# Perceiver layer: causal cross-attention, linear attention and block-quantised gated feed-forward

A Trainium2 kernel in raw Bass, and a series of changes to it. Each change is traced through the code, then its result is given.

The kernel handles T tiles of 128 rows, two batch entries of 64 rows each, through three stages: softmax cross-attention (`x_`), linear attention with feature maps (`l_`) and a quantised gated feed-forward (`f_`). PE, Activation, Vector and Pool each run `body(x, l, f)` on three neighbouring tiles at once, with two bodies before and two after a `Fori` loop, so the stages form a software pipeline. PE does the matmuls and transposes into the PSUM tensors `XA`, `XS`, `LF`, `LA`, `FG` and `FU`; Activation and Vector evacuate them to SBUF, Pool computes the reciprocal square roots and `kblk`, and Sync loads and stores. Each event has its own semaphore; those of the stages are raised once per tile, and a consumer of tile `t`'s result waits for `t + 1`. The softmax shift is split into three bf16 parts in `nm`, transposed, and added to the scores in PSUM through `sel`.

## The inputs

The reference program's inputs, by name, type and shape:

~~~text
x: float32 [32, 64, 128]
ctx_1024: float32 [32, 1601, 128]
L0_xattn_Wq: float32 [128, 128]
L0_xattn_bq: float32 [128]
L0_xattn_Wk: float32 [128, 128]
L0_xattn_bk: float32 [128]
L0_xattn_Wv: float32 [128, 128]
L0_xattn_bv: float32 [128]
L0_xattn_Wo: float32 [128, 128]
L0_xattn_bo: float32 [128]
L0_attn_W_qkv: float32 [384, 128]
L0_attn_proj: float32 [16, 8, 128]
L0_attn_W_out: float32 [128, 128]
L0_attn_b_out: float32 [128]
L0_ffn_w_gate: float32 [352, 128]
L0_ffn_w_up: float32 [352, 128]
L0_ffn_w_down: float32 [128, 352]
~~~

## The kernel

This version passes the check below.

~~~python
from contextlib import ExitStack
from types import SimpleNamespace
import concourse.bass as bass
from concourse import mybir
F32 = mybir.dt.float32
BF16 = mybir.dt.bfloat16
U32 = mybir.dt.uint32
ALU = mybir.AluOpType
ACT = mybir.ActivationFunctionType
AX = mybir.AxisListType.X
P = 128
EPS = 1e-5
MASKED = -1e38
EXPONENT = 0x7F800000
BLOCK = 16
SIXTH = 1.0 / 6.0
NUDGE = 1.0 + 2.0 ** -22
FLOOR = 1e-12
ROUNDER = 1.5 * 2.0 ** 22
EVENTS = """
x_loaded0 x_loaded c_loaded0 c_loaded w_loaded b_loaded proj_zero proj_loaded ident_zero ident_made
mask_made sel_made hm_made ones_made wcat_zero fw_loaded vb_made va_made
wT_psum wT_ready fw_absmax fw_scale fw_nscale fw_rscale fw_y fw_exp fw_rounder fw_t fw_q fw_quant fwT_psum fwT_ready
x_stats x_mv x_var x_rstd x_norm x_ctx x_inT_psum x_inT x_qkv_psum x_qT x_kT x_v0 x_v1 x_kblk x_s_psum x_negmax
x_nm1 x_nr1 x_nm2 x_nm3 x_nmT_psum x_nmT x_shifted x_p x_pT_psum x_pT_a x_pT_v x_o_psum x_ro x_on x_onT_psum
x_onT x_out_psum x_outb x_done
l_stats l_mv l_var l_rstd l_norm l_inT_psum l_inT l_qkv_psum l_qkT l_v0 l_v1
l_fk0 l_fk1 l_fk2 l_fk3 l_ek0 l_ek1 l_ek2 l_ek3 l_pk0 l_pk1 l_pk2 l_pk3
l_fq0 l_fq1 l_fq2 l_fq3 l_eq0 l_eq1 l_eq2 l_eq3 l_pq0 l_pq1 l_pq2 l_pq3
l_kvT_psum l_kvT l_kv_psum l_kv l_oT_psum l_oT l_o_psum l_z0 l_z1 l_rz l_a0 l_a1 l_anT_psum l_anT l_out_psum
l_outb l_done
f_stats f_mv f_var f_rstd f_norm f_absmax f_scale f_nscale f_rscale f_y f_exp f_rounder f_t f_q f_xq
f_xqT_psum f_xqT f_gate_psum f_up_psum f_tanh f_silu f_h f_habsmax f_hscale f_hnscale f_hrscale f_hy f_hexp f_hrounder f_ht
f_hq0 f_hq f_hqT_psum f_hqT f_out_psum f_done f_stored
""".split()
def perceiver(nc, x, ctx_in, Wq, bq, Wk, bk, Wv, bv, Wo, bo, W_qkv, proj, W_out, b_out, w_gate, w_up, w_down, out):
    B, S, D = x.shape
    H, HD, F = proj.shape
    INNER = w_gate.shape[0]
    T = B * S // P
    HP = H // 2
    EXTRA = HD + 1
    SCALE = float(HD) ** -0.5
    GB, DB = D // BLOCK, INNER // BLOCK
    CH = 4
    REST = INNER - 2 * P
    WCAT = 6 * D + INNER
    assert S == 64 and D == P and H * HD == P and F == P and 2 * P < INNER <= 3 * P
    with ExitStack() as stack:
        def sb(name, shape, dt=F32):
            return stack.enter_context(nc.sbuf_tensor(name, shape, dt))
        def ps(name, shape, dt=F32):
            return stack.enter_context(nc.psum_tensor(name, shape, dt))
        s = SimpleNamespace(**{n: stack.enter_context(nc.semaphore(n)) for n in EVENTS})
        xall = sb("xall", [P, T, D])
        call = sb("call", [P, T, D])
        oall = sb("oall", [P, T, D])
        ident = sb("ident", [P, P])
        identb = sb("identb", [P, P], BF16)
        maskb = sb("maskb", [P, 8, S], BF16)
        sel = sb("sel", [3 * H, H, S], BF16)
        hm = sb("hm", [P, H])
        ones_row = sb("ones_row", [1, 512], BF16)
        mone = sb("mone", [P, 1])
        epst = sb("epst", [P, 2])
        w_sb = sb("w_sb", [P, 4, D])
        wqkv_in = sb("wqkv_in", [P, 3, D])
        wout_in = sb("wout_in", [P, D])
        wqkvT = sb("wqkvT", [P, 4, D])
        projb = sb("projb", [P, H, F])
        bcol = sb("bcol", [P, 2])
        brow = sb("brow", [P, 3, D])
        wcat = sb("wcat", [P, WCAT])
        wy = sb("wy", [P, WCAT])
        we = sb("we", [P, WCAT])
        wsc = sb("wsc", [P, 4, WCAT // BLOCK])
        fwT = sb("fwT", [P, 2, 3 * D])
        dwT = sb("dwT", [P, 3, D])
        count = sb("count", [P, 1])
        xst = sb("xst", [P, 6])
        xmv = sb("xmv", [P, 2])
        xrs = sb("xrs", [P, 2])
        xn = sb("xn", [P, D])
        cin = sb("cin", [P, D])
        inT = sb("inT", [P, 2, P])
        ctxTT = sb("ctxTT", [P, 2, 2, S])
        qT = sb("qT", [P, P])
        kT = sb("kT", [P, P])
        vb = sb("vb", [P, 2, HP, 2 * EXTRA])
        kblk = sb("kblk", [P, 2, H, S])
        negmax = sb("negmax", [P, H])
        negres = sb("negres", [P, H])
        nm = sb("nm", [P, 3, H], BF16)
        nmT = sb("nmT", [3 * H, P], BF16)
        prob = sb("prob", [P, H * S])
        probT = sb("probT", [P, HP, P])
        xro = sb("xro", [P, H])
        xon = sb("xon", [P, D])
        xonT = sb("xonT", [P, P])
        xob = sb("xob", [P, D])
        lst = sb("lst", [P, 6])
        lmv = sb("lmv", [P, 2])
        lrs = sb("lrs", [P, 2])
        ln = sb("ln", [P, D])
        lnT = sb("lnT", [P, P])
        qkT = sb("qkT", [P, 2, P])
        va = sb("va", [P, H, 32])
        ebuf = sb("ebuf", [P, 2, 512])
        kp = sb("kp", [P, H, F])
        qp = sb("qp", [P, H, P])
        kvT = sb("kvT", [P, 512])
        kv = sb("kv", [P, H, 32])
        loT = sb("loT", [P, 512])
        lz = sb("lz", [P, H])
        lrz = sb("lrz", [P, H])
        lan = sb("lan", [P, D])
        lanT = sb("lanT", [P, P])
        lob = sb("lob", [P, D])
        fst = sb("fst", [P, 6])
        fmv = sb("fmv", [P, 2])
        frs = sb("frs", [P, 2])
        fn = sb("fn", [P, D])
        fsc = sb("fsc", [P, 4, GB])
        fy = sb("fy", [P, D])
        fe = sb("fe", [P, D])
        fxq = sb("fxq", [P, D])
        fxT = sb("fxT", [P, P])
        fth = sb("fth", [P, INNER])
        fh = sb("fh", [P, INNER])
        hsc = sb("hsc", [P, 4, DB])
        hy = sb("hy", [P, INNER])
        he = sb("he", [P, INNER])
        hq = sb("hq", [P, INNER])
        hqT = sb("hqT", [P, 3, P])
        XA = ps("XA", [P, 512])
        XS = ps("XS", [P, 1024])
        LF = ps("LF", [P, 2, 512])
        LA = ps("LA", [P, 512])
        FG = ps("FG", [P, 512])
        FU = ps("FU", [P, 512])
        x_v = x.rearrange("(t b) s d -> (b s) t d", b=2)
        out_v = out.rearrange("(t b) s d -> (b s) t d", b=2)
        c_v = ctx_in.rearrange("(t b) s d -> b s t d", b=2)
        block = stack.enter_context(nc.Block())
        @block.sync
        def _(sp):
            sp.dma_start(xall[:, 0, :], x_v[:, 0, :]).then_inc(s.x_loaded0, 16)
            for b in range(2):
                sp.dma_start(call[S * b:S * b + S, 0, :], c_v[b, 0:S, 0, :]).then_inc(s.c_loaded0, 16)
            for n, w in enumerate((Wq, Wk, Wv, Wo)):
                sp.dma_start(w_sb[:, n, :], w).then_inc(s.w_loaded, 16)
            sp.dma_start(bcol[:, 0:1], bq.rearrange("(p a) -> p a", a=1)).then_inc(s.b_loaded, 16)
            sp.dma_start(bcol[:, 1:2], bk.rearrange("(p a) -> p a", a=1)).then_inc(s.b_loaded, 16)
            for n, b in enumerate((bv, bo, b_out)):
                sp.dma_start(brow[:, n, :], b.rearrange("(a n) -> a n", a=1)
                             .to_broadcast([P, D])).then_inc(s.b_loaded, 16)
            sp.dma_start(wqkv_in[:, :, :], W_qkv.rearrange("(c p) k -> p c k", p=P)).then_inc(s.w_loaded, 16)
            sp.dma_start(wout_in[:, :], W_out).then_inc(s.w_loaded, 16)
            sp.dma_start(xall[:, 1:T, :], x_v[:, 1:T, :]).then_inc(s.x_loaded, 16)
            for b in range(2):
                sp.dma_start(call[S * b:S * b + S, 1:T, :], c_v[b, 0:S, 1:T, :]).then_inc(s.c_loaded, 16)
            with sp.Fori(0, T) as t:
                sp.wait_ge(s.f_done, t + 1)
                sp.dma_start(out_v[:, t, :], oall[:, t, :]).then_inc(s.f_stored, 16)
            sp.wait_ge(s.f_stored, 16 * T)
        @block.gpsimd
        def _(pool):
            pool.memset(ident[:, :], 0.0).then_inc(s.ident_zero, 1)
            pool.memset(identb[:, :], 0.0).then_inc(s.ident_zero, 1)
            pool.memset(hm[:, :], 1.0).then_inc(s.ident_zero, 1)
            pool.memset(maskb[:, :, :], 0.0).then_inc(s.ident_zero, 1)
            pool.memset(sel[:, :, :], 0.0).then_inc(s.ident_zero, 1)
            pool.memset(epst[:, 0:1], EPS).then_inc(s.ident_zero, 1)
            pool.memset(epst[:, 1:2], -0.5).then_inc(s.ident_zero, 1)
            pool.memset(ones_row[:, :], 1.0).then_inc(s.ones_made, 1)
            pool.wait_ge(s.ident_zero, 7)
            for m in (ident, identb):
                pool.affine_select(out=m[:, :], in_=m[:, :], compare_op=ALU.not_equal, fill=1.0, base=0,
                                   pattern=[[-1, P]], channel_multiplier=1).then_inc(s.ident_made, 1)
            pool.affine_select(out=hm[:, :], in_=hm[:, :], compare_op=ALU.is_ge, fill=0.0, base=0,
                               pattern=[[-HD, H]], channel_multiplier=1).then_inc(s.hm_made, 1)
            pool.wait_ge(s.hm_made, 1)
            pool.affine_select(out=hm[:, :], in_=hm[:, :], compare_op=ALU.is_ge, fill=0.0, base=HD - 1,
                               pattern=[[HD, H]], channel_multiplier=-1).then_inc(s.hm_made, 1)
            for b in range(2):
                pool.wait_ge(s.hm_made, 2)
                if b:
                    pool.wait_ge(s.mask_made, b)
                m = maskb[S * b:S * b + S, :, :]
                pool.affine_select(out=m, in_=m, compare_op=ALU.is_ge, fill=MASKED, base=0,
                                   pattern=[[0, 8], [-1, S]], channel_multiplier=1).then_inc(s.mask_made, 1)
            pool.wait_ge(s.mask_made, 2)
            for part in range(3):
                if part:
                    pool.wait_ge(s.sel_made, part)
                pool.affine_select(out=sel[:, :, :], in_=sel[:, :, :], compare_op=ALU.not_equal, fill=1.0,
                                   base=-H * part, pattern=[[-1, H], [0, S]],
                                   channel_multiplier=1).then_inc(s.sel_made, 1)
            pool.wait_ge(s.sel_made, 3)
            pool.memset(vb[:, :, :, :], 0.0).then_inc(s.vb_made, 1)
            pool.memset(va[:, :, :], 0.0).then_inc(s.va_made, 1)
            pool.wait_ge(s.vb_made, 1)
            pool.wait_ge(s.va_made, 1)
            for b in range(2):
                half = slice(S * b, S * b + S)
                col = EXTRA * b + HD
                if b:
                    pool.wait_ge(s.vb_made, 2)
                    pool.wait_ge(s.va_made, 2)
                pool.memset(vb[half, :, :, col:col + 1], 1.0).then_inc(s.vb_made, 1)
                pool.memset(va[half, :, col:col + 1], 1.0).then_inc(s.va_made, 1)
            pool.wait_ge(s.vb_made, 3)
            pool.wait_ge(s.va_made, 3)
            pool.memset(projb[:, :, :], 0.0).then_inc(s.proj_zero, 1)
            pool.memset(wcat[:, :], 0.0).then_inc(s.wcat_zero, 1)
            pool.wait_ge(s.proj_zero, 1)
            for h in range(H):
                pool.dma_start(projb[HD * h:HD * h + HD, h, :], proj[h]).then_inc(s.proj_loaded, 16)
            pool.wait_ge(s.wcat_zero, 1)
            for n, w in enumerate((w_gate, w_up)):
                at = 3 * D * n
                pool.dma_start(wcat[:, at:at + 2 * D].rearrange("p (c k) -> p c k", c=2),
                               w[0:2 * P, :].rearrange("(c p) k -> p c k", p=P)).then_inc(s.fw_loaded, 16)
                pool.dma_start(wcat[0:REST, at + 2 * D:at + 3 * D], w[2 * P:INNER, :]).then_inc(s.fw_loaded, 16)
            pool.dma_start(wcat[:, 6 * D:WCAT], w_down).then_inc(s.fw_loaded, 16)
            def rstd(t, mv_ready, mv, var_ready, rs, rstd_ready):
                pool.wait_ge(mv_ready, t + 1)
                pool.tensor_tensor(rs[:, 0:1], mv[:, 1:2], epst[:, 0:1], ALU.add).then_inc(var_ready, 1)
                pool.wait_ge(var_ready, t + 1)
                pool.tensor_tensor(rs[:, 1:2], rs[:, 0:1], epst[:, 1:2], ALU.pow).then_inc(rstd_ready, 1)
            def x_rstd(t):
                rstd(t, s.x_mv, xmv, s.x_var, xrs, s.x_rstd)
            def l_rstd(t):
                rstd(t, s.l_mv, lmv, s.l_var, lrs, s.l_rstd)
            def f_rstd(t):
                rstd(t, s.f_mv, fmv, s.f_var, frs, s.f_rstd)
            def x_ctx(t):
                pool.wait_ge(s.x_inT_psum, t)
                pool.tensor_copy(cin[:, :], call[:, t, :]).then_inc(s.x_ctx, 1)
            def x_kblk(t):
                pool.wait_ge(s.x_kT, t + 1)
                pool.wait_ge(s.x_s_psum, t)
                for b in range(2):
                    last = pool.tensor_tensor(
                        kblk[:, b, :, :], kT[:, S * b:S * b + S].unsqueeze(1).to_broadcast([P, H, S]),
                        hm[:, :].unsqueeze(2).to_broadcast([P, H, S]), ALU.mult)
                last.then_inc(s.x_kblk, 1)
            def body(x, l, f):
                if x is not None:
                    x_ctx(x)
                    x_rstd(x)
                if l is not None:
                    l_rstd(l)
                if f is not None:
                    f_rstd(f)
                if x is not None:
                    x_kblk(x)
            pool.wait_ge(s.hm_made, 2)
            pool.wait_ge(s.c_loaded0, 32)
            body(0, None, None)
            pool.wait_ge(s.c_loaded, 32)
            body(1, 0, None)
            with pool.Fori(2, T) as i:
                body(i, i - 1, i - 2)
            body(None, T - 1, T - 2)
            body(None, None, T - 1)
        @block.tensor
        def _(pe):
            def weights():
                pe.wait_ge(s.ident_made, 2)
                pe.wait_ge(s.w_loaded, 16 * 6)
                for n in range(3):
                    pe.transpose(LA[:, P * n:P * n + P], wqkv_in[:, n, :], ident[:, :])
                pe.transpose(LA[:, 3 * P:4 * P], wout_in[:, :], ident[:, :]).then_inc(s.wT_psum, 1)
            def ffn_weights():
                pe.wait_ge(s.fw_quant, 1)
                for n, bank in enumerate((FG, FU)):
                    for c in range(3):
                        rows = P if c < 2 else REST
                        last = pe.transpose(bank[:, P * c:P * c + rows],
                                            wcat[0:rows, 3 * D * n + D * c:3 * D * n + D * c + D],
                                            ident[0:rows, 0:rows])
                last.then_inc(s.fwT_psum, 1)
                pe.wait_ge(s.fwT_ready, 1)
                for c in range(3):
                    cols = P if c < 2 else REST
                    last = pe.transpose(FG[0:cols, P * c:P * c + P],
                                        wcat[:, 6 * D + P * c:6 * D + P * c + cols], ident[:, :])
                last.then_inc(s.fwT_psum, 1)
            def x_inT(t):
                pe.wait_ge(s.x_norm, t + 1)
                pe.wait_ge(s.x_ctx, t + 1)
                pe.wait_ge(s.x_outb, t)
                pe.transpose(XA[:, 0:P], xn[:, :], ident[:, :])
                pe.transpose(XA[:, P:2 * P], cin[:, :], ident[:, :]).then_inc(s.x_inT_psum, 1)
            def x_qkv(t):
                pe.wait_ge(s.x_inT, t + 1)
                pe.matmul(XA[:, 0:P], w_sb[:, 0, :], inT[:, 0, :], start=True, stop=True)
                pe.matmul(XA[:, P:2 * P], w_sb[:, 1, :], inT[:, 1, :], start=True, stop=True)
                for b in range(2):
                    last = pe.matmul(XS[:, P * b:P * b + P],
                                     ctxTT[:, b, :, :].rearrange("p o k -> p (o k)"),
                                     w_sb[:, 2, :], start=True, stop=True)
                last.then_inc(s.x_qkv_psum, 1)
            def x_scores(t):
                pe.wait_ge(s.x_qT, t + 1)
                pe.wait_ge(s.x_kblk, t + 1)
                pe.wait_ge(s.x_v1, t + 1)
                for g in range(2):
                    for b in range(2):
                        pe.matmul(XS[S * b:S * b + S, 512 * g:512 * g + 512], qT[:, S * b:S * b + S],
                                  kblk[:, b, 8 * g:8 * g + 8, :], start=True, stop=False)
                    last = pe.matmul(XS[:, 512 * g:512 * g + 512], identb[:, :], maskb[:, :, :],
                                     start=False, stop=True)
                last.then_inc(s.x_s_psum, 1)
            def x_negmax(t):
                pe.wait_ge(s.x_nm3, t + 1)
                pe.matmul(XA[0:3 * H, 0:P], nm[:, :, :].rearrange("p a h -> p (a h)"), identb[:, :], start=True,
                          stop=True).then_inc(s.x_nmT_psum, 1)
            def x_shift(t):
                pe.wait_ge(s.x_nmT, t + 1)
                for g in range(2):
                    last = pe.matmul(XS[:, 512 * g:512 * g + 512], nmT[:, :], sel[:, 8 * g:8 * g + 8, :],
                                     start=False, stop=True, skip_group_check=True)
                last.then_inc(s.x_shifted, 1)
            def x_probT(t):
                pe.wait_ge(s.x_p, t + 1)
                for hp in range(HP):
                    last = pe.transpose(XS[:, P * hp:P * hp + P], prob[:, P * hp:P * hp + P], ident[:, :])
                last.then_inc(s.x_pT_psum, 1)
            def x_pv(t):
                pe.wait_ge(s.x_pT_a, t + 1)
                pe.wait_ge(s.x_pT_v, t + 1)
                for hp in range(HP):
                    for b in range(2):
                        last = pe.matmul(XA[S * b:S * b + S, 2 * EXTRA * hp:2 * EXTRA * (hp + 1)],
                                         probT[:, hp, S * b:S * b + S], vb[:, b, hp, :], start=True, stop=True)
                last.then_inc(s.x_o_psum, 1)
            def x_onT(t):
                pe.wait_ge(s.x_on, t + 1)
                pe.transpose(XA[:, 0:P], xon[:, :], ident[:, :]).then_inc(s.x_onT_psum, 1)
            def x_out(t):
                pe.wait_ge(s.x_onT, t + 1)
                pe.matmul(XA[:, 0:D], xonT[:, :], w_sb[:, 3, :], start=True, stop=True).then_inc(s.x_out_psum, 1)
            def l_inT(t):
                pe.wait_ge(s.l_norm, t + 1)
                pe.wait_ge(s.l_outb, t)
                pe.transpose(LA[:, 0:P], ln[:, :], ident[:, :]).then_inc(s.l_inT_psum, 1)
            def l_qkv(t):
                pe.wait_ge(s.l_inT, t + 1)
                pe.wait_ge(s.l_pq3, t)
                for n in range(2):
                    pe.matmul(LA[:, P * n:P * n + P], wqkvT[:, n, :], lnT[:, :], start=True, stop=True)
                pe.matmul(LF[:, 1, 0:P], lnT[:, :], wqkvT[:, 2, :], start=True, stop=True).then_inc(s.l_qkv_psum, 1)
            def l_feature_k(t, c):
                if c == 0:
                    pe.wait_ge(s.l_qkT, t + 1)
                    pe.wait_ge(s.l_v1, t + 1)
                else:
                    if c >= 2:
                        pe.wait_ge((s.l_pk0, s.l_pk1)[c - 2], t + 1)
                pe.matmul(LF[:, c % 2, :], ones_row[:, 0:P], ones_row[:, :], start=True, stop=False)
                pe.matmul(LF[:, c % 2, :], qkT[:, 1, :], projb[:, CH * c:CH * c + CH, :], start=False,
                          stop=True).then_inc((s.l_fk0, s.l_fk1, s.l_fk2, s.l_fk3)[c], 1)
            def l_feature_q(t, c):
                pe.wait_ge((s.l_pk2, s.l_pk3, s.l_pq0, s.l_pq1)[c], t + 1)
                pe.matmul(LF[:, c % 2, :], ones_row[:, 0:P], ones_row[:, :], start=True, stop=True)
                for j in range(CH):
                    last = pe.matmul(LF[:, c % 2, P * j:P * j + P], projb[:, CH * c + j, :], qkT[:, 0, :],
                                     start=False, stop=True, skip_group_check=True)
                last.then_inc((s.l_fq0, s.l_fq1, s.l_fq2, s.l_fq3)[c], 1)
            def l_kvT(t):
                pe.wait_ge(s.l_pk3, t + 1)
                for h in range(H):
                    j, a = h % 4, h // 4
                    last = pe.matmul(LA[32 * j:32 * j + 32, P * a:P * a + P], va[:, h, :], kp[:, h, :],
                                     start=True, stop=True)
                last.then_inc(s.l_kvT_psum, 1)
            def l_kv(t):
                pe.wait_ge(s.l_kvT, t + 1)
                for a in range(4):
                    last = pe.transpose(LA[:, P * a:P * a + P], kvT[:, P * a:P * a + P], ident[:, :])
                last.then_inc(s.l_kv_psum, 1)
            def l_oT(t):
                pe.wait_ge(s.l_kv, t + 1)
                pe.wait_ge(s.l_pq3, t + 1)
                for h in range(H):
                    j, a = h % 4, h // 4
                    last = pe.matmul(LA[32 * j:32 * j + 32, P * a:P * a + P], kv[:, h, :], qp[:, h, :],
                                     start=True, stop=True)
                last.then_inc(s.l_oT_psum, 1)
            def l_o(t):
                pe.wait_ge(s.l_oT, t + 1)
                for a in range(4):
                    last = pe.transpose(LA[:, P * a:P * a + P], loT[:, P * a:P * a + P], ident[:, :])
                last.then_inc(s.l_o_psum, 1)
            def l_anT(t):
                pe.wait_ge(s.l_a1, t + 1)
                pe.wait_ge(s.l_a0, t + 1)
                pe.transpose(LA[:, 0:P], lan[:, :], ident[:, :]).then_inc(s.l_anT_psum, 1)
            def l_out(t):
                pe.wait_ge(s.l_anT, t + 1)
                pe.matmul(LA[:, 0:D], lanT[:, :], wqkvT[:, 3, :], start=True, stop=True).then_inc(s.l_out_psum, 1)
            def f_xqT(t):
                pe.wait_ge(s.f_xq, t + 1)
                pe.wait_ge(s.f_hqT, t)
                pe.transpose(FG[:, 0:P], fxq[:, :], ident[:, :]).then_inc(s.f_xqT_psum, 1)
            def f_gate_up(t):
                pe.wait_ge(s.f_xqT, t + 1)
                pe.wait_ge(s.f_done, t)
                pe.matmul(FG[:, 0:INNER], fxT[:, :], fwT[:, 0, 0:INNER], start=True, stop=True).then_inc(s.f_gate_psum, 1)
                pe.matmul(FU[:, 0:INNER], fxT[:, :], fwT[:, 1, 0:INNER], start=True, stop=True).then_inc(s.f_up_psum, 1)
            def f_hqT(t):
                pe.wait_ge(s.f_hq, t + 1)
                for c in range(3):
                    cols = P if c < 2 else REST
                    last = pe.transpose(FG[0:cols, P * c:P * c + P], hq[:, P * c:P * c + cols], ident[:, :])
                last.then_inc(s.f_hqT_psum, 1)
            def f_down(t):
                pe.wait_ge(s.f_hqT, t + 1)
                for c in range(3):
                    rows = P if c < 2 else REST
                    last = pe.matmul(FU[:, 0:D], hqT[0:rows, c, :], dwT[0:rows, c, :], start=(c == 0), stop=(c == 2))
                last.then_inc(s.f_out_psum, 1)
            def body(x, l, f):
                if x is not None:
                    x_inT(x)
                if l is not None:
                    l_inT(l)
                if f is not None:
                    f_xqT(f)
                if x is not None:
                    x_qkv(x)
                if l is not None:
                    l_qkv(l)
                    l_feature_k(l, 0)
                if f is not None:
                    f_gate_up(f)
                if l is not None:
                    l_feature_k(l, 1)
                if x is not None:
                    x_scores(x)
                if l is not None:
                    l_feature_k(l, 2)
                    l_feature_k(l, 3)
                if x is not None:
                    x_negmax(x)
                if l is not None:
                    l_feature_q(l, 0)
                if x is not None:
                    x_shift(x)
                if l is not None:
                    l_kvT(l)
                    l_feature_q(l, 1)
                if x is not None:
                    x_probT(x)
                if l is not None:
                    l_kv(l)
                    l_feature_q(l, 2)
                if f is not None:
                    f_hqT(f)
                if x is not None:
                    x_pv(x)
                if l is not None:
                    l_feature_q(l, 3)
                if f is not None:
                    f_down(f)
                if l is not None:
                    l_oT(l)
                if x is not None:
                    x_onT(x)
                if l is not None:
                    l_o(l)
                if x is not None:
                    x_out(x)
                if l is not None:
                    l_anT(l)
                    l_out(l)
            weights()
            pe.wait_ge(s.mask_made, 2)
            pe.wait_ge(s.sel_made, 3)
            pe.wait_ge(s.vb_made, 3)
            body(0, None, None)
            pe.wait_ge(s.wT_ready, 1)
            pe.wait_ge(s.ones_made, 1)
            pe.wait_ge(s.va_made, 3)
            pe.wait_ge(s.proj_loaded, 16 * H)
            body(1, 0, None)
            ffn_weights()
            pe.wait_ge(s.fwT_ready, 2)
            with pe.Fori(2, T) as i:
                body(i, i - 1, i - 2)
            body(None, T - 1, T - 2)
            body(None, None, T - 1)
        @block.scalar
        def _(act):
            def x_inT(t):
                act.wait_ge(s.x_inT_psum, t + 1)
                act.activation(inT[:, :, :], XA[:, 0:2 * P], ACT.Copy)
                act.activation(ctxTT[:, :, :, :], XA[:, P:2 * P].rearrange("p (b k) -> p b k", b=2)
                               .unsqueeze(2).to_broadcast([P, 2, 2, S]), ACT.Copy).then_inc(s.x_inT, 1)
            def x_qkT(t):
                act.wait_ge(s.x_qkv_psum, t + 1)
                act.activation(qT[:, :], XA[:, 0:P], ACT.Identity, bias=bcol[:, 0:1]).then_inc(s.x_qT, 1)
                act.wait_ge(s.x_kblk, t)
                act.activation(kT[:, :], XA[:, P:2 * P], ACT.Identity, bias=bcol[:, 1:2]).then_inc(s.x_kT, 1)
            def x_nmT(t):
                act.wait_ge(s.x_nmT_psum, t + 1)
                act.activation(nmT[:, :], XA[0:3 * H, 0:P], ACT.Copy).then_inc(s.x_nmT, 1)
            def x_exp(t):
                act.wait_ge(s.x_shifted, t + 1)
                act.activation(prob[:, :], XS[:, :], ACT.Exp, scale=SCALE).then_inc(s.x_p, 1)
            def x_pT(t):
                act.wait_ge(s.x_pT_psum, t + 1)
                act.wait_ge(s.x_o_psum, t)
                act.activation(probT[:, 0:HP // 2, :], XS[:, 0:512], ACT.Copy).then_inc(s.x_pT_a, 1)
            def x_onT(t):
                act.wait_ge(s.x_onT_psum, t + 1)
                act.activation(xonT[:, :], XA[:, 0:P], ACT.Copy).then_inc(s.x_onT, 1)
            def l_inT(t):
                act.wait_ge(s.l_inT_psum, t + 1)
                act.activation(lnT[:, :], LA[:, 0:P], ACT.Copy).then_inc(s.l_inT, 1)
            def l_qkT(t):
                act.wait_ge(s.l_qkv_psum, t + 1)
                act.activation(qkT[:, :, :], LA[:, 0:2 * P], ACT.Copy).then_inc(s.l_qkT, 1)
            def l_exp_k(t, c):
                act.wait_ge((s.l_fk0, s.l_fk1, s.l_fk2, s.l_fk3)[c], t + 1)
                act.wait_ge((s.l_pq2, s.l_pq3, s.l_pk0, s.l_pk1)[c], t if c < 2 else t + 1)
                act.activation(ebuf[:, c % 2, :], LF[:, c % 2, :], ACT.Exp, bias=minus_one).then_inc(
                    (s.l_ek0, s.l_ek1, s.l_ek2, s.l_ek3)[c], 1)
            def l_exp_q(t, c):
                act.wait_ge((s.l_fq0, s.l_fq1, s.l_fq2, s.l_fq3)[c], t + 1)
                act.activation(ebuf[:, c % 2, :], LF[:, c % 2, :], ACT.Exp, bias=minus_one).then_inc(
                    (s.l_eq0, s.l_eq1, s.l_eq2, s.l_eq3)[c], 1)
            def l_kvT(t):
                act.wait_ge(s.l_kvT_psum, t + 1)
                act.activation(kvT[:, :], LA[:, :], ACT.Copy).then_inc(s.l_kvT, 1)
            def l_kv(t):
                act.wait_ge(s.l_kv_psum, t + 1)
                act.activation(kv[:, :, :], LA[:, :], ACT.Copy).then_inc(s.l_kv, 1)
            def l_oT(t):
                act.wait_ge(s.l_oT_psum, t + 1)
                act.activation(loT[:, :], LA[:, :], ACT.Copy).then_inc(s.l_oT, 1)
            def l_anT(t):
                act.wait_ge(s.l_anT_psum, t + 1)
                act.activation(lanT[:, :], LA[:, 0:P], ACT.Copy).then_inc(s.l_anT, 1)
            def f_xqT(t):
                act.wait_ge(s.f_xqT_psum, t + 1)
                act.activation(fxT[:, :], FG[:, 0:P], ACT.Copy).then_inc(s.f_xqT, 1)
            def f_tanh(t):
                act.wait_ge(s.f_gate_psum, t + 1)
                act.wait_ge(s.f_silu, t)
                act.activation(fth[:, :], FG[:, 0:INNER], ACT.Tanh, scale=0.5).then_inc(s.f_tanh, 1)
            def f_hqT(t):
                act.wait_ge(s.f_hqT_psum, t + 1)
                act.wait_ge(s.f_out_psum, t)
                act.activation(hqT[:, 0:2, :], FG[:, 0:2 * P], ACT.Copy)
                act.activation(hqT[0:REST, 2, :], FG[0:REST, 2 * P:3 * P], ACT.Copy).then_inc(s.f_hqT, 1)
            def body(x, l, f):
                if x is not None:
                    x_inT(x)
                if l is not None:
                    l_inT(l)
                if f is not None:
                    f_xqT(f)
                if x is not None:
                    x_qkT(x)
                if l is not None:
                    l_qkT(l)
                    l_exp_k(l, 0)
                if f is not None:
                    f_tanh(f)
                if l is not None:
                    l_exp_k(l, 1)
                    l_exp_k(l, 2)
                    l_exp_k(l, 3)
                if x is not None:
                    x_nmT(x)
                if l is not None:
                    l_exp_q(l, 0)
                if x is not None:
                    x_exp(x)
                if l is not None:
                    l_kvT(l)
                    l_exp_q(l, 1)
                if x is not None:
                    x_pT(x)
                if l is not None:
                    l_kv(l)
                    l_exp_q(l, 2)
                if f is not None:
                    f_hqT(f)
                if l is not None:
                    l_exp_q(l, 3)
                    l_oT(l)
                if x is not None:
                    x_onT(x)
                if l is not None:
                    l_anT(l)
            minus_one = mone[:, 0:1]
            act.wait_ge(s.wT_psum, 1)
            act.activation(wqkvT[:, :, :], LA[:, :], ACT.Copy).then_inc(s.wT_ready, 1)
            act.wait_ge(s.b_loaded, 16 * 5)
            act.wait_ge(s.ones_made, 2)
            body(0, None, None)
            body(1, 0, None)
            act.wait_ge(s.fwT_psum, 1)
            act.activation(fwT[:, 0, 0:INNER], FG[:, 0:INNER], ACT.Copy)
            act.activation(fwT[:, 1, 0:INNER], FU[:, 0:INNER], ACT.Copy).then_inc(s.fwT_ready, 1)
            act.wait_ge(s.fwT_psum, 2)
            act.activation(dwT[:, 0:2, :], FG[:, 0:2 * P], ACT.Copy)
            act.activation(dwT[0:REST, 2, :], FG[0:REST, 2 * P:3 * P], ACT.Copy).then_inc(s.fwT_ready, 1)
            with act.Fori(2, T) as i:
                body(i, i - 1, i - 2)
            body(None, T - 1, T - 2)
            body(None, None, T - 1)
        @block.vector
        def _(dve):
            def blocks(ap):
                return ap.rearrange("p (n b) -> p n b", b=BLOCK)
            def over(ap, n):
                return ap.unsqueeze(2).to_broadcast([P, n, BLOCK])
            def stats(t, st, st_ready, mv, mv_ready):
                dve.bn_stats(st[:, :], xall[:, t, :]).then_inc(st_ready, 1)
                dve.wait_ge(st_ready, t + 1)
                dve.tensor_copy(count[:, :], st[:, 0:1])
                dve.bn_aggr(mv[:, :], st[:, :]).then_inc(mv_ready, 1)
            def x_stats(t):
                stats(t, xst, s.x_stats, xmv, s.x_mv)
            def x_norm(t):
                dve.wait_ge(s.x_rstd, t + 1)
                dve.tensor_scalar(xn[:, :], xall[:, t, :], xmv[:, 0:1], xrs[:, 1:2], ALU.subtract,
                                  ALU.mult).then_inc(s.x_norm, 1)
            def x_v(t):
                dve.wait_ge(s.x_qkv_psum, t + 1)
                dve.wait_ge(s.x_o_psum, t)
                for odd, event in enumerate((s.x_v0, s.x_v1)):
                    half = slice(S * odd, S * odd + S)
                    dve.tensor_tensor(
                        vb[half, :, :, EXTRA * odd:EXTRA * odd + HD],
                        XS[half, 0:2 * P].rearrange("p (b n o d) -> p b n o d", b=2, n=HP, o=2)[:, :, :, odd, :],
                        brow[half, 0, :].rearrange("p (n o d) -> p n o d", n=HP, o=2)[:, :, odd, :]
                        .unsqueeze(1).to_broadcast([S, 2, HP, HD]), ALU.add).then_inc(event, 1)
            def x_max(t):
                dve.wait_ge(s.x_s_psum, t + 1)
                dve.tensor_reduce(negmax[:, :], XS[:, :].rearrange("p (h k) -> p h k", k=S), AX, ALU.max,
                                  negate=True).then_inc(s.x_negmax, 1)
                dve.wait_ge(s.x_negmax, t + 1)
                dve.tensor_copy(nm[:, 0, :], negmax[:, :]).then_inc(s.x_nm1, 1)
                dve.wait_ge(s.x_nm1, t + 1)
                dve.tensor_tensor(negres[:, :], negmax[:, :], nm[:, 0, :], ALU.subtract).then_inc(s.x_nr1, 1)
                dve.wait_ge(s.x_nr1, t + 1)
                dve.tensor_copy(nm[:, 1, :], negres[:, :]).then_inc(s.x_nm2, 1)
                dve.wait_ge(s.x_nm2, t + 1)
                dve.tensor_tensor(nm[:, 2, :], negres[:, :], nm[:, 1, :], ALU.subtract).then_inc(s.x_nm3, 1)
            def x_pT(t):
                dve.wait_ge(s.x_pT_psum, t + 1)
                dve.tensor_copy(probT[:, HP // 2:HP, :], XS[:, 512:1024].rearrange("p (n q) -> p n q", q=P)
                                ).then_inc(s.x_pT_v, 1)
            def x_on(t):
                dve.wait_ge(s.x_o_psum, t + 1)
                o = XA[:, 0:H * EXTRA].rearrange("p (h e) -> p h e", e=EXTRA)
                dve.reciprocal(xro[:, :], o[:, :, HD]).then_inc(s.x_ro, 1)
                dve.wait_ge(s.x_ro, t + 1)
                dve.tensor_tensor(xon[:, :].rearrange("p (h d) -> p h d", d=HD), o[:, :, 0:HD],
                                  xro[:, :].unsqueeze(2).to_broadcast([P, H, HD]), ALU.mult).then_inc(s.x_on, 1)
            def x_out(t):
                dve.wait_ge(s.x_out_psum, t + 1)
                dve.tensor_tensor(xob[:, :], XA[:, 0:D], brow[:, 1, :], ALU.add).then_inc(s.x_outb, 1)
                dve.wait_ge(s.x_outb, t + 1)
                dve.tensor_tensor(xall[:, t, :], xall[:, t, :], xob[:, :], ALU.add).then_inc(s.x_done, 1)
            def l_stats(t):
                dve.wait_ge(s.x_done, t + 1)
                stats(t, lst, s.l_stats, lmv, s.l_mv)
            def l_norm(t):
                dve.wait_ge(s.l_rstd, t + 1)
                dve.tensor_scalar(ln[:, :], xall[:, t, :], lmv[:, 0:1], lrs[:, 1:2], ALU.subtract,
                                  ALU.mult).then_inc(s.l_norm, 1)
            def l_v(t):
                dve.wait_ge(s.l_qkv_psum, t + 1)
                dve.wait_ge(s.l_kvT_psum, t)
                for b, event in enumerate((s.l_v0, s.l_v1)):
                    half = slice(S * b, S * b + S)
                    dve.tensor_copy(va[half, :, EXTRA * b:EXTRA * b + HD],
                                    LF[half, 1, 0:P].rearrange("p (h d) -> p h d", d=HD)).then_inc(event, 1)
            def l_feature_k(t, c):
                dve.wait_ge((s.l_ek0, s.l_ek1, s.l_ek2, s.l_ek3)[c], t + 1)
                if c == 0:
                    dve.wait_ge(s.l_kvT_psum, t)
                dve.scalar_tensor_tensor(out=kp[:, CH * c:CH * c + CH, :],
                                         in0=ebuf[:, c % 2, :].rearrange("p (h f) -> p h f", h=CH), scalar=1.0,
                                         in1=LF[:, c % 2, :].rearrange("p (h f) -> p h f", h=CH), op0=ALU.min,
                                         op1=ALU.max).then_inc((s.l_pk0, s.l_pk1, s.l_pk2, s.l_pk3)[c], 1)
            def l_feature_q(t, c):
                dve.wait_ge((s.l_eq0, s.l_eq1, s.l_eq2, s.l_eq3)[c], t + 1)
                if c == 0:
                    dve.wait_ge(s.l_oT_psum, t)
                dve.scalar_tensor_tensor(out=qp[:, CH * c:CH * c + CH, :],
                                         in0=ebuf[:, c % 2, :].rearrange("p (h f) -> p h f", h=CH), scalar=1.0,
                                         in1=LF[:, c % 2, :].rearrange("p (h f) -> p h f", h=CH), op0=ALU.min,
                                         op1=ALU.max).then_inc((s.l_pq0, s.l_pq1, s.l_pq2, s.l_pq3)[c], 1)
            def l_an(t):
                dve.wait_ge(s.l_o_psum, t + 1)
                o = LA[:, :].rearrange("p (h e) -> p h e", e=32)
                for b, event in enumerate((s.l_z0, s.l_z1)):
                    half = slice(S * b, S * b + S)
                    dve.tensor_scalar(lz[half, :], o[half, :, EXTRA * b + HD], 1e-8, None,
                                      ALU.add).then_inc(event, 1)
                dve.wait_ge(s.l_z0, t + 1)
                dve.wait_ge(s.l_z1, t + 1)
                dve.reciprocal(lrz[:, :], lz[:, :]).then_inc(s.l_rz, 1)
                dve.wait_ge(s.l_rz, t + 1)
                for b, event in enumerate((s.l_a0, s.l_a1)):
                    half = slice(S * b, S * b + S)
                    dve.tensor_tensor(lan[half, :].rearrange("p (h d) -> p h d", d=HD),
                                      o[half, :, EXTRA * b:EXTRA * b + HD],
                                      lrz[half, :].unsqueeze(2).to_broadcast([S, H, HD]),
                                      ALU.mult).then_inc(event, 1)
            def l_out(t):
                dve.wait_ge(s.l_out_psum, t + 1)
                dve.tensor_tensor(lob[:, :], LA[:, 0:D], brow[:, 2, :], ALU.add).then_inc(s.l_outb, 1)
                dve.wait_ge(s.l_outb, t + 1)
                dve.tensor_tensor(xall[:, t, :], xall[:, t, :], lob[:, :], ALU.add).then_inc(s.l_done, 1)
            def f_stats(t):
                dve.wait_ge(s.l_done, t + 1)
                stats(t, fst, s.f_stats, fmv, s.f_mv)
            def f_norm(t):
                dve.wait_ge(s.f_rstd, t + 1)
                dve.tensor_scalar(fn[:, :], xall[:, t, :], fmv[:, 0:1], frs[:, 1:2], ALU.subtract,
                                  ALU.mult).then_inc(s.f_norm, 1)
            def quantise(t, n, src, sc, y, e, q, floor, half, absmax, scale, nscale, rscale, y_ready, exp_ready,
                         rounder, t_ready, q_ready, done):
                dve.tensor_reduce(sc[:, 0, :], blocks(src), AX, ALU.max, apply_absolute_value=True).then_inc(absmax, 1)
                dve.wait_ge(absmax, t + 1)
                dve.tensor_scalar(sc[:, 1, :], sc[:, 0, :], SIXTH, floor, ALU.mult, ALU.max).then_inc(scale, 1)
                dve.wait_ge(scale, t + 1)
                dve.tensor_scalar(sc[:, 2, :], sc[:, 1, :], NUDGE, None, ALU.mult).then_inc(nscale, 1)
                dve.wait_ge(nscale, t + 1)
                dve.reciprocal(sc[:, 3, :], sc[:, 2, :]).then_inc(rscale, 1)
                dve.wait_ge(rscale, t + 1)
                dve.tensor_tensor(blocks(y), blocks(src), over(sc[:, 3, :], n), ALU.mult).then_inc(y_ready, 1)
                dve.wait_ge(y_ready, t + 1)
                dve.tensor_scalar(e.bitcast(U32), y.bitcast(U32), EXPONENT, None, ALU.bitwise_and).then_inc(exp_ready, 1)
                dve.wait_ge(exp_ready, t + 1)
                dve.tensor_scalar(e, e, 1.0, ROUNDER, ALU.max, ALU.mult).then_inc(rounder, 1)
                dve.wait_ge(rounder, t + 1)
                dve.tensor_tensor(y, y, e, ALU.add).then_inc(t_ready, 1)
                dve.wait_ge(t_ready, t + 1)
                dve.tensor_tensor(y, y, e, ALU.subtract).then_inc(q_ready, 1)
                dve.wait_ge(q_ready, t + 1)
                dve.scalar_tensor_tensor(out=blocks(q), in0=blocks(y), scalar=half, in1=over(sc[:, 1, :], n),
                                         op0=ALU.mult, op1=ALU.mult).then_inc(done, 1)
            def f_quantise_x(t):
                dve.wait_ge(s.f_norm, t + 1)
                quantise(t, GB, fn[:, :], fsc, fy[:, :], fe[:, :], fxq[:, :], FLOOR, 1.0, s.f_absmax, s.f_scale,
                         s.f_nscale, s.f_rscale, s.f_y, s.f_exp, s.f_rounder, s.f_t, s.f_q, s.f_xq)
            def f_h(t):
                dve.wait_ge(s.f_tanh, t + 1)
                dve.scalar_tensor_tensor(out=fh[:, :], in0=fth[:, :], scalar=1.0, in1=FG[:, 0:INNER], op0=ALU.add,
                                         op1=ALU.mult).then_inc(s.f_silu, 1)
                dve.wait_ge(s.f_silu, t + 1)
                dve.wait_ge(s.f_up_psum, t + 1)
                dve.tensor_tensor(fh[:, :], fh[:, :], FU[:, 0:INNER], ALU.mult).then_inc(s.f_h, 1)
                dve.wait_ge(s.f_h, t + 1)
                quantise(t, DB, fh[:, :], hsc, hy[:, :], he[:, :], hq[:, :], 2 * FLOOR, 0.5, s.f_habsmax, s.f_hscale,
                         s.f_hnscale, s.f_hrscale, s.f_hy, s.f_hexp, s.f_hrounder, s.f_ht, s.f_hq0, s.f_hq)
            def f_out(t):
                dve.wait_ge(s.f_out_psum, t + 1)
                dve.tensor_tensor(oall[:, t, :], FU[:, 0:D], xall[:, t, :], ALU.add).then_inc(s.f_done, 1)
            def body(x, l, f):
                if x is not None:
                    x_stats(x)
                if l is not None:
                    l_stats(l)
                if f is not None:
                    f_stats(f)
                if x is not None:
                    x_norm(x)
                if l is not None:
                    l_norm(l)
                if f is not None:
                    f_norm(f)
                    f_quantise_x(f)
                if x is not None:
                    x_v(x)
                if l is not None:
                    l_v(l)
                    l_feature_k(l, 0)
                    l_feature_k(l, 1)
                if x is not None:
                    x_max(x)
                if l is not None:
                    l_feature_k(l, 2)
                    l_feature_k(l, 3)
                if f is not None:
                    f_h(f)
                if l is not None:
                    l_feature_q(l, 0)
                    l_feature_q(l, 1)
                if x is not None:
                    x_pT(x)
                if l is not None:
                    l_feature_q(l, 2)
                if x is not None:
                    x_on(x)
                if l is not None:
                    l_feature_q(l, 3)
                if f is not None:
                    f_out(f)
                if x is not None:
                    x_out(x)
                if l is not None:
                    l_an(l)
                    l_out(l)
            dve.memset(mone[:, :], -1.0).then_inc(s.ones_made, 1)
            dve.wait_ge(s.x_loaded0, 16)
            dve.wait_ge(s.b_loaded, 16 * 5)
            dve.wait_ge(s.vb_made, 3)
            body(0, None, None)
            dve.wait_ge(s.x_loaded, 16)
            dve.wait_ge(s.va_made, 3)
            dve.wait_ge(s.fw_loaded, 16 * 5)
            quantise(0, WCAT // BLOCK, wcat[:, :], wsc, wy[:, :], we[:, :], wcat[:, :], FLOOR, 1.0, s.fw_absmax,
                     s.fw_scale, s.fw_nscale, s.fw_rscale, s.fw_y, s.fw_exp, s.fw_rounder, s.fw_t, s.fw_q, s.fw_quant)
            body(1, 0, None)
            with dve.Fori(2, T) as i:
                body(i, i - 1, i - 2)
            body(None, T - 1, T - 2)
            body(None, None, T - 1)
_INS = ["x", "ctx_1024", "L0_xattn_Wq", "L0_xattn_bq", "L0_xattn_Wk", "L0_xattn_bk", "L0_xattn_Wv", "L0_xattn_bv",
        "L0_xattn_Wo", "L0_xattn_bo", "L0_attn_W_qkv", "L0_attn_proj", "L0_attn_W_out", "L0_attn_b_out",
        "L0_ffn_w_gate", "L0_ffn_w_up", "L0_ffn_w_down"]
def kernel(**inputs):
    import numpy as np
    import concourse.bacc as bacc
    from concourse.bass_utils import run_bass_kernel_spmd
    nc = bacc.Bacc("TRN2", target_bir_lowering=False, num_devices=1)
    arrays, args = {}, []
    for name in _INS:
        a = np.ascontiguousarray(inputs[name])
        arrays[f"in_{name}"] = a
        args.append(nc.dram_tensor(f"in_{name}", a.shape, mybir.dt.from_np(a.dtype), kind="ExternalInput").ap())
    args.append(nc.dram_tensor("out_0", inputs["x"].shape, F32, kind="ExternalOutput").ap())
    perceiver(nc, *args)
    return run_bass_kernel_spmd(nc, [arrays], core_ids=[0]).results[0]["out_0"]
~~~

## The check

Each version is built for the chip and then run in the instruction-level simulator with its race detector on. The run must end, and the outputs must be finite and agree with the reference within bounds. A version can fail by a data race (a PSUM bank conflict among them), a semaphore race, a deadlock, NaN or inf, wrong values, a read of memory that it has not written, or a refusal by the build. The simulator fills memory that was never written with NaN and refuses most reads of bytes that still belong to an earlier tile.

## Change 1, to the kernel above

~~~diff
--- before.py
+++ after.py
@@ -76,7 +76,6 @@
         wsc = sb("wsc", [P, 4, WCAT // BLOCK])
         fwT = sb("fwT", [P, 2, 3 * D])
         dwT = sb("dwT", [P, 3, D])
-        count = sb("count", [P, 1])
         xst = sb("xst", [P, 6])
         xmv = sb("xmv", [P, 2])
         xrs = sb("xrs", [P, 2])
@@ -189,14 +188,12 @@
                 m = maskb[S * b:S * b + S, :, :]
                 pool.affine_select(out=m, in_=m, compare_op=ALU.is_ge, fill=MASKED, base=0,
                                    pattern=[[0, 8], [-1, S]], channel_multiplier=1).then_inc(s.mask_made, 1)
-            pool.wait_ge(s.mask_made, 2)
             for part in range(3):
                 if part:
                     pool.wait_ge(s.sel_made, part)
                 pool.affine_select(out=sel[:, :, :], in_=sel[:, :, :], compare_op=ALU.not_equal, fill=1.0,
                                    base=-H * part, pattern=[[-1, H], [0, S]],
                                    channel_multiplier=1).then_inc(s.sel_made, 1)
-            pool.wait_ge(s.sel_made, 3)
             pool.memset(vb[:, :, :, :], 0.0).then_inc(s.vb_made, 1)
             pool.memset(va[:, :, :], 0.0).then_inc(s.va_made, 1)
             pool.wait_ge(s.vb_made, 1)
@@ -623,7 +620,7 @@
             def stats(t, st, st_ready, mv, mv_ready):
                 dve.bn_stats(st[:, :], xall[:, t, :]).then_inc(st_ready, 1)
                 dve.wait_ge(st_ready, t + 1)
-                dve.tensor_copy(count[:, :], st[:, 0:1])
+                dve.nop()
                 dve.bn_aggr(mv[:, :], st[:, :]).then_inc(mv_ready, 1)
             def x_stats(t):
                 stats(t, xst, s.x_stats, xmv, s.x_mv)
~~~

The change deletes the `count` buffer, puts `dve.nop()` where `stats` copied into it, and drops the Pool waits on `s.mask_made` and `s.sel_made` around the `sel` selects. Two things are to be checked: whether `bn_aggr` reads `st` only after `bn_stats` has written it, and whether every later access to `maskb` and `sel` is still ordered after the selects that fill them.

`bn_stats` carries `.then_inc(st_ready, 1)`, and each of `x_stats`, `l_stats` and `f_stats` rises once per tile. So `dve.wait_ge(st_ready, t + 1)` passes only when tile `t`'s statistics are in `st`, and it stands in front of `bn_aggr`. The deleted copy wrote `count`, which no line reads, and the nop touches no memory.

The second `maskb` select works on partitions 64 to 127. The `sel` selects work on another buffer, on partitions 0 to 47, zeroed under `pool.wait_ge(s.ident_zero, 7)`. The third of them still waits for `sel_made` at 2. By the Trainium skill's "GPSIMD Engine Reference" an instruction completes only when all eight cores are done, and each core runs its instructions in order, so both `maskb` selects are finished by then. The `vb` and `va` memsets share no byte with the last select.

PE reaches `x_scores` and `x_shift` only past `pe.wait_ge(s.mask_made, 2)` and `pe.wait_ge(s.sel_made, 3)`, the full counts of two and three increments.

Verdict: it passes the check.

Result: the version passed the check.

## Change 2, to the kernel above

~~~diff
--- before.py
+++ after.py
@@ -315,8 +315,7 @@
                 last.then_inc(s.x_s_psum, 1)
             def x_negmax(t):
                 pe.wait_ge(s.x_nm3, t + 1)
-                pe.matmul(XA[0:3 * H, 0:P], nm[:, :, :].rearrange("p a h -> p (a h)"), identb[:, :], start=True,
-                          stop=True).then_inc(s.x_nmT_psum, 1)
+                pe.transpose(XA[0:3 * H, 0:P // 2].bitcast(BF16), nm[:, :, :], identb[:, :]).then_inc(s.x_nmT_psum, 1)
             def x_shift(t):
                 pe.wait_ge(s.x_nmT, t + 1)
                 for g in range(2):
~~~

The change replaces the matmul by `identb` in `x_negmax` with a PE transpose of `nm` whose output is the first `P // 2` words of `XA` viewed as bf16. Two things are to be checked: whether the transpose of `nm[:, :, :]` puts all `3 * H` rows in the order `sel` expects, and whether `x_nmT` reads `XA` in the dtype and extent in which it was written.

`nm` is [P, 3, H] without gaps, so column `16 * a + h` lands on partition `16 * a + h`. `sel` has its ones at row `H * part + h` for head `h` and all 64 keys, so the row order agrees.

The transpose fills 64 words per row, while `x_nmT` still reads `XA[0:3 * H, 0:P]` as 128 fp32 words. By the Trainium skill's "PSUM — Partial Sum Buffer", 2-byte outputs pack in pairs and bytes not written keep their data. Words 0 to 63 therefore read close to the values of queries 1, 3, ..., 127, and words 64 to 127 still hold the query projection from `x_qkv`. All are written and finite, but the shift is wrong.

`x_shift` adds one number to all keys of a query and head. In `prob` it becomes a common factor of the value columns and the ones column of `vb`, and `x_on` divides one by the other. The shift only keeps `ACT.Exp` in fp32 range, about 240 either way in shifted score at `SCALE` = 8 ** -0.5. Queries come from rows that `x_norm` normalises, so unless the context or the weights are very large the scores and these shifts stay inside that range, where the quotient is unchanged up to rounding.

Verdict: it passes the check.

Result: the version passed the check.

## Change 3, to the kernel above

~~~diff
--- before.py
+++ after.py
@@ -506,7 +506,7 @@
                 act.activation(kT[:, :], XA[:, P:2 * P], ACT.Identity, bias=bcol[:, 1:2]).then_inc(s.x_kT, 1)
             def x_nmT(t):
                 act.wait_ge(s.x_nmT_psum, t + 1)
-                act.activation(nmT[:, :], XA[0:3 * H, 0:P], ACT.Copy).then_inc(s.x_nmT, 1)
+                act.activation(nmT[:, :], XA[0:3 * H, 0:P // 2].bitcast(BF16), ACT.Copy).then_inc(s.x_nmT, 1)
             def x_exp(t):
                 act.wait_ge(s.x_shifted, t + 1)
                 act.activation(prob[:, :], XS[:, :], ACT.Exp, scale=SCALE).then_inc(s.x_p, 1)
@@ -623,7 +623,6 @@
             def stats(t, st, st_ready, mv, mv_ready):
                 dve.bn_stats(st[:, :], xall[:, t, :]).then_inc(st_ready, 1)
                 dve.wait_ge(st_ready, t + 1)
-                dve.tensor_copy(count[:, :], st[:, 0:1])
                 dve.bn_aggr(mv[:, :], st[:, :]).then_inc(mv_ready, 1)
             def x_stats(t):
                 stats(t, xst, s.x_stats, xmv, s.x_mv)
~~~

The change makes `x_nmT` read the first `P // 2` words of `XA` as bf16, and removes the copy into `count` between `bn_stats` and `bn_aggr` in `stats`. Two things are to be checked: whether `x_negmax` leaves in `XA` bf16 values laid out as `x_nmT` reads them, and whether the wait on `st_ready` alone makes `bn_aggr` see the finished `st`.

The matmul in `x_negmax` writes `XA[0:3 * H, 0:P]` as fp32. `nm` and `identb` are bf16 and each output is one `nm` value times 1, so the value fills a word's high half and the low half is zero. `x_nmT` reads 64 words as 128 bf16 elements: element 2w is 0, element 2w + 1 is the value of query w. Even queries get no shift and odd ones get another query's maximum, so the layouts disagree.

`sel` has ones for all 64 keys of a head, so `x_shift` adds one finite number per query and head. After `ACT.Exp` it is a common factor of the value columns and the ones column of `vb`, and `xro` divides it out; keys at `MASKED` still give 0. The shift serves only fp32 range, about 240 either way in shifted score, and inside it the quotient is the same up to rounding; scores of queries from rows that `x_norm` normalises stay there unless the context or the weights are very large.

`bn_stats` raises `st_ready` on completion, once per tile, and `dve.wait_ge(st_ready, t + 1)` stands directly before `bn_aggr`. No line reads `count`.

Verdict: it passes the check.

Result: the version passed the check.

## Change 4, to the kernel above

~~~diff
--- before.py
+++ after.py
@@ -189,14 +189,12 @@
                 m = maskb[S * b:S * b + S, :, :]
                 pool.affine_select(out=m, in_=m, compare_op=ALU.is_ge, fill=MASKED, base=0,
                                    pattern=[[0, 8], [-1, S]], channel_multiplier=1).then_inc(s.mask_made, 1)
-            pool.wait_ge(s.mask_made, 2)
             for part in range(3):
                 if part:
                     pool.wait_ge(s.sel_made, part)
                 pool.affine_select(out=sel[:, :, :], in_=sel[:, :, :], compare_op=ALU.not_equal, fill=1.0,
                                    base=-H * part, pattern=[[-1, H], [0, S]],
                                    channel_multiplier=1).then_inc(s.sel_made, 1)
-            pool.wait_ge(s.sel_made, 3)
             pool.memset(vb[:, :, :, :], 0.0).then_inc(s.vb_made, 1)
             pool.memset(va[:, :, :], 0.0).then_inc(s.va_made, 1)
             pool.wait_ge(s.vb_made, 1)
~~~

The change removes two Pool waits during setup, the one on `s.mask_made` before the `sel` selects and the one on `s.sel_made` after them. Two things are to be checked: whether each Pool instruction after the removed waits touches only bytes whose earlier writes are still waited for, and whether PE waits for all of `maskb` and `sel` before `x_scores` and `x_shift` read them.

`pool.wait_ge(s.ident_zero, 7)` covers all seven memsets that raise it, those of `maskb` and `sel` among them, so the first `sel` select reads finished zeros. The second `maskb` select may still run then, but it is on partitions 64 to 127 of another buffer, while `sel` lies on partitions 0 to 47. The later `sel` selects rewrite the same bytes and keep their waits on `sel_made` at 1 and 2.

The `vb` and `va` memsets span 128 partitions. The wait for `sel_made` at 2 stands before them. A Pool instruction completes only when all eight cores are done, and each core works in order, so both `maskb` selects have finished. Of the selects only the third on `sel` can be in flight, and it touches neither `vb` nor `va`. The half memsets then wait for `vb_made` and `va_made` at 1.

PE passes `pe.wait_ge(s.mask_made, 2)` and `pe.wait_ge(s.sel_made, 3)` before `body(0, None, None)`. Two and three increments exist in all, so both buffers are complete before the first `x_scores` and `x_shift`.

Verdict: it passes the check.

Result: the version passed the check.
